# A change to a kernel

A Trainium2 kernel in raw Bass. Each change is traced through the code before it is run; then its result is given, and at the end why.

## The inputs

From the reference program:

~~~python
kernel_name = 'mk_xattn_ffn_d2_seqx_r4_4a14dd'
~~~

The reference program's inputs, by name, type and shape:

~~~text
x: float32 [8, 256, 512]
ctx_1024: float32 [8, 256, 256]
mask_BxS2_bf1: bool [8, 256]
L0_xattn_Wq: float32 [512, 2048]
L0_xattn_Wk: float32 [256, 2048]
L0_xattn_Wv: float32 [256, 2048]
L0_xattn_Wo: float32 [2048, 512]
L0_xattn_gq: float32 [128]
L0_xattn_gk: float32 [128]
L0_ffn_gate_w: float32 [2048, 512]
L0_ffn_gate_b: float32 [2048]
L0_ffn_val_w: float32 [2048, 512]
L0_ffn_val_b: float32 [2048]
L0_ffn_out_w: float32 [512, 2048]
L0_ffn_out_b: float32 [512]
L1_xattn_Wq: float32 [512, 2048]
L1_xattn_Wk: float32 [256, 1024]
L1_xattn_Wv: float32 [256, 1024]
L1_xattn_Wo: float32 [2048, 512]
L1_ffn_lut: float32 [16]
L1_ffn_gate_idx: int32 [1376, 512]
L1_ffn_up_idx: int32 [1376, 512]
L1_ffn_down_idx: int32 [512, 1376]
~~~

## The kernel

This version passes the check below. Parts that the changes do not touch are left out, as marked.

~~~python
from contextlib import ExitStack
import concourse.bass as bass
from concourse import mybir
F32, F16, BF16 = mybir.dt.float32, mybir.dt.float16, mybir.dt.bfloat16
I32, U8 = mybir.dt.int32, mybir.dt.uint8
ALU = mybir.AluOpType
ACT = mybir.ActivationFunctionType
AX = mybir.AxisListType.X
RMAX = bass.bass_isa.ReduceOp.max
RADD = bass.bass_isa.ReduceOp.add
ds = bass.ds
P = 128
T, D = 2048, 512
B, S = 8, 256
C = 256
# ... lines 16 to 18 left out
NT, KD, KC, ST = T // P, D // P, C // P, S // P
# ... lines 20 to 26 left out
HI, LO = 0, 1
ROUND = 12582912.0
MASKED = 1e30
X_UP = 2.0 ** 10
# ... lines 31 to 33 left out
Q_DOWN = 2.0 ** -18
KV_DOWN = 2.0 ** -21
# ... lines 36 to 41 left out
    def sb(self, name, shape, dt=F32):
        return self.enter_context(self.nc.sbuf_tensor(f"{self.stage}_{name}", shape, dt))
# ... lines 44 to 55 left out
def power_scales(dve, link, scale, inverse, greatest):
    bits = scale.bitcast(I32)
# ... lines 58 to 69 left out
def settle(eng, passed):
    eng.sem_inc(passed, 1)
def load_inputs(nc, io, g):
    with Scope(nc, "load") as s:
# ... lines 74 to 80 left out
        s_scale = s.sem("scale")
# ... lines 82 to 91 left out
        def _(act):
# ... lines 93 to 95 left out
            for k in range(KC):
                nc.scalar.activation(g.cT[:, HI, k, :], ctx32[:, k, :], ACT.Copy,
                                     scale=g.ctx_scale[:, 0:1]).then_inc(s_hi, 1)
# ... lines 99 to 132 left out
def normalize_all(nc, g, xT, stage):
    with Scope(nc, stage) as s:
# ... lines 135 to 138 left out
        bank = [s.ps(f"bank{n}", [P, KD, P]) for n in range(2)]
        s_stats, s_aggr, s_var, s_rstd = s.sem("stats"), s.sem("aggr"), s.sem("var"), s.sem("rstd")
        s_passed = s.sem("passed")
# ... lines 142 to 144 left out
        def columns(half, t):
            return xT[:, half, :, ds(t * P, P)]
# ... lines 147 to 153 left out
        def _(dve):
# ... lines 155 to 163 left out
            def center(t, n, free=None):
                if free is not None:
                    dve.wait_ge(s_turned, free)
                nc.vector.tensor_scalar(xn[:, n, :], g.x[:, ds(t, 1), :].rearrange("p a d -> p (a d)"),
                                        mean_var[:, ds(t, 1), 0], rstd[:, ds(t, 1)],
# ... lines 169 to 182 left out
        def _(pe):
            def turn(t, n, free=None):
                pe.wait_ge(s_xn, t + 1)
                if free is not None:
                    pe.wait_ge(s_lo, free)
                for k in range(KD):
                    mm = nc.tensor.transpose(bank[n][:, k, :], xn[:, n, k * P:(k + 1) * P], g.ident32[:, :])
                mm.then_inc(s_turned, 1)
            turn(0, 0)
            turn(1, 1)
            with pe.Fori(1, NT // 2) as i:
                for n in range(2):
                    turn(2 * i + n, n, 2 * i + n - 1)
        @block.scalar
        def _(act):
            with act.Fori(0, NT // 2) as i:
                for n in range(2):
                    act.wait_ge(s_turned, 2 * i + n + 1)
                    settle(act, s_passed)
                    nc.scalar.activation(columns(HI, 2 * i + n), bank[n][:, :, :], ACT.Copy,
                                         scale=X_UP).then_inc(s_hi, 1)
def attention(nc, io, g, layer):
    rms = layer == 0
    KV = HG if rms else HG // 2
    WK = KV * P
    NI = NG * B
    pieces = [KD, KC * WK // 512, KC * WK // 512, HG]
    starts = [sum(pieces[:n]) for n in range(5)]
    NP = starts[4]
    LOOK, PER_LOOK, PER_SPLIT = (4, 3, 4) if rms else (5, 2, 5)
    AHEAD = 1 if rms else 2
    with Scope(nc, f"l{layer}x") as top:
        xT = top.sb("xT", [P, 2, KD, T], F16)
        W = top.sb("W", [P, 2, 2, NP * 512], F16)
# ... lines 217 to 226 left out
        if rms:
            natural = s.sb("natural", [P, 4, HG, P])
            square = s.sb("square", [P, 2, HG, P])
            sums = s.sb("sums", [P, 4, HG])
            variance = s.sb("variance", [P, 4, HG])
            root = s.sb("root", [P, 4, HG])
            rnorm = s.sb("rnorm", [P, 4, HG])
        else:
# ... lines 235 to 241 stand in the diff
        negmax = s.sb("negmax", [P, HG, ST])
        bias = s.sb("bias", [P, HG, ST])
        rowsum = s.sb("rowsum", [P, HG, ST])
        recip = s.sb("recip", [P, HG, ST])
        recip2 = s.sb("recip2", [P, HG, ST])
        proj_ps = [s.ps(f"proj{n}", [P, 512]) for n in range(2)]
        turn_ps = [s.ps(f"turn{n}", [P, 512]) for n in range(2)]
        score_ps = [s.ps(f"score{n}", [P, ST, S]) for n in range(2)]
        out_ps = [s.ps(f"out{n}", [P, 512]) for n in range(2)]
        s_passed = s.sem("passed")
# ... lines 252 to 254 left out
        s_turned, s_qk_hi, s_qk_lo, s_v_hi, s_v_lo = (s.sem(n) for n in ("turned", "qk_hi", "qk_lo", "v_hi", "v_lo"))
        s_score, s_masked, s_max, s_bias, s_exp, s_recip, s_recip2, s_norm = (
            s.sem(n) for n in ("score", "masked", "max", "bias", "exp", "recip", "recip2", "norm"))
        s_pt, s_pt_hi, s_pt_lo, s_att, s_att_hi, s_att_lo, s_y, s_x = (
# ... lines 259 to 261 left out
        PREP = 4 + 4 + 4 + (9 if rms else 6)
        def w_piece(par, part, n, a=0, b=512):
            return W[:, ds(par, 1), part, n * 512 + a:n * 512 + b].rearrange("p a c -> p (a c)")
        def w_q(par, part, k, a=0, b=512):
            return w_piece(par, part, starts[0] + k, a, b)
        def w_kv(par, part, which, k, a=0, b=WK):
# ... lines 268 to 274 stand in the diff
            m = n - 2
            if m < 0:
                m, a = m + NPROJ, a - 1
            if rms:
                if m < 4:
# ... lines 280 to 282 left out
            elif m < 3:
                pe.wait_ge(s_qk_lo, 3 * a + m + 1)
            else:
                pe.wait_ge(s_v_lo, a + 1)
        def xt(part, k, b, tt=None):
            if tt is None:
                return xT[:, part, k, ds(b * S, S)]
            return xT[:, part, k, ds(b * S + tt * P, P)]
        def ct(part, k, b, tt=None):
            if tt is None:
                return g.cT[:, part, k, ds(b * S, S)]
            return g.cT[:, part, k, ds(b * S + tt * P, P)]
        def pe_project(pe, a, b, par, n):
            free_proj(pe, a, n)
            out = proj_ps[n % 2]
            if rms:
                tt = n % 2
                if n < 2:
                    mm = exact_product(pe, out[:, :], lambda p, k: xt(p, k, b, tt), lambda p, k: w_q(par, p, k), KD)
# ... lines 302 to 313 stand in the diff
                                       lambda p, k: ct(p, k, b), KC)
            else:
                for tt in range(ST):
                    mm = exact_product(pe, out[:, tt * WK:(tt + 1) * WK], lambda p, k: ct(p, k, b, tt),
                                       lambda p, k: w_kv(par, p, 2, k), KC)
            mm.then_inc(s_proj, 1)
# ... lines 320 to 326 stand in the diff
                for tt in range(ST):
                    mm = nc.tensor.transpose(turn_ps[n % 2][:, h * S + tt * P:h * S + (tt + 1) * P],
                                             natural[:, 2 * (n // 2) + tt, 2 * (n % 2) + h, :], g.ident32[:, :])
# ... lines 330 to 337 stand in the diff
                                   lambda p, k: qT[:, buf(qT, i), p, h, tt * P:(tt + 1) * P].rearrange("p a c -> p (a c)"),
                                   lambda p, k: kT[:, buf(kT, i), p, h * KV // HG, :].rearrange("p a c -> p (a c)"), 1)
            mm.then_inc(s_score, 1)
        def pe_turn_probs(pe, i, h):
            pe.wait_ge(s_norm, 4 * i + h + 1)
            if rms:
                if h < 2:
                    pe.wait_ge(s_qk_lo, 4 * i + 3 + h)
                else:
                    pe.wait_ge(s_pt_lo, 4 * i + h - 1)
            else:
                pe.wait_ge(s_pt_lo, 4 * i + h - 1)
            for kt in range(ST):
                for qt in range(ST):
# ... lines 352 to 354 left out
        def pe_values(pe, i, pair):
            if pair == 0:
                pe.wait_ge(s_v_lo, (2 if rms else 1) * (i + 1))
            pe.wait_ge(s_x, 2 * i - 1 + pair)
            def product(heads, out, value, prob):
                for ready, parts in ((s_pt_hi, ((HI, HI), (LO, HI))), (s_pt_lo, ((HI, LO),))):
                    pe.wait_ge(ready, 4 * i + heads)
                    mm = exact_product(pe, out, value, prob, ST, ready is s_pt_hi, ready is s_pt_lo, parts)
                return mm
            if rms:
# ... lines 365 to 371 stand in the diff
                             lambda p, k: probsT[:, p, pair, k, :, :].rearrange("p h q -> p (h q)"))
            mm.then_inc(s_att, 1)
        def pe_output(pe, i, tt, par, pairs=(0, 1)):
            def product(pair, first, last, parts):
                return exact_product(pe, out_ps[tt][:, :],
                                     lambda p, k: oT[:, p, 2 * pair + k, tt * P:(tt + 1) * P],
                                     lambda p, k: w_piece(par, p, starts[3] + 2 * pair + k), 2, first, last, parts)
            if 0 in pairs:
                pe.wait_ge(s_att_lo, 2 * i + tt + 1)
                product(0, True, False, ((HI, HI), (HI, LO), (LO, HI)))
            if 1 in pairs:
                pe.wait_ge(s_att_hi, 2 * i + 2)
                product(1, False, False, ((HI, HI), (HI, LO)))
                pe.wait_ge(s_att_lo, 2 * i + 2)
                product(1, False, True, ((LO, HI),)).then_inc(s_y, 1)
        def pe_body(pe, i, parB, bA, parA, new_weights=None):
            a = i + 1
# ... lines 389 to 423 stand in the diff
                pe_scores(pe, i, 2)
                A(0)
                pe_turn_probs(pe, i, 1)
                pe_scores(pe, i, 3)
                A(1)
# ... lines 429 to 439 stand in the diff
                pe_output(pe, i, 1, parB)
        def act_exp(act, i, h, parB):
            act.wait_ge(s_bias, 4 * i + h + 1)
            act.wait_ge(s_pt, 4 * i + h - 1)
            if not rms:
                settle(act, s_passed)
            for qt in range(ST):
                src = score_ps[h % 2][:, qt, :] if rms else masked[:, h % 2, qt, :]
                ins = nc.scalar.activation(probs[:, h % 2, qt, :], src, ACT.Exp, bias=bias[:, h, qt:qt + 1],
                                           scale=g.coef0[:, 0:1] if rms else factor[:, ds(parB, 1), 4],
                                           accum_out=rowsum[:, h, qt:qt + 1])
            ins.then_inc(s_exp, 1)
        def act_square(act, a, n):
            act.wait_ge(s_proj, 6 * a + n + 1)
            act.wait_ge(s_sum, 4 * a + n - 1)
            nc.scalar.activation(square[:, n % 2, :, :].rearrange("p h c -> p (h c)"), proj_ps[n % 2][:, :],
                                 ACT.Square).then_inc(s_square, 1)
        def probsT_of(part, h):
            return probsT[:, part, h // 2, :, h % 2, :]
        def act_probsT(act, i, h):
            act.wait_ge(s_pt, 4 * i + h + 1)
            act.wait_ge(s_att, 2 * i - 1 + h // 2)
            nc.scalar.activation(probsT_of(HI, h), turn_ps[h % 2][:, :].rearrange("p (k q) -> p k q", k=ST),
                                 ACT.Copy).then_inc(s_pt_hi, 1)
        def act_attention(act, i, pair):
            act.wait_ge(s_att, 2 * i + pair + 1)
# ... lines 466 to 474 stand in the diff
                act.wait_ge(s_turned, 4 * a + n + 1)
                act.wait_ge(s_score, 4 * a)
                nc.scalar.activation(qk_part(a, HI, n), turn_ps[n % 2][:, :], ACT.Copy,
                                     scale=1.0 if n < 2 else g.gain[:, 0:1]).then_inc(s_qk_hi, 1)
            else:
                act.wait_ge(s_proj, 4 * a + n + 1)
                if not isinstance(a, int):
# ... lines 482 to 501 stand in the diff
            act.wait_ge(s_prep, PREP * (group + 1))
            if not isinstance(group, int):
                act.wait_ge(s_y, 2 * B * (group - 1) + 2)
            settle(act, s_passed)
            nc.scalar.activation(W[:, ds(par, 1), HI, ds(n * 512, 512)].rearrange("p a c -> p (a c)"),
                                 stage[:, ds(n * 512, 512)], ACT.Copy,
# ... lines 508 to 544 stand in the diff
                if A:
                    act_qk(act, a, 0)
                act_probsT(act, i, 1)
                act_exp(act, i, 3, parB)
                if A:
                    act_qk(act, a, 1)
                    act_qk(act, a, 2)
                act_probsT(act, i, 2)
                act_attention(act, i, 0)
                act_probsT(act, i, 3)
                if A:
                    act_exp(act, a, 0, parA)
                    act_v(act, a, 0)
                act_attention(act, i, 1)
                if A:
                    act_exp(act, a, 1, parA)
                if extra:
                    extra()
        def dve_bias(dve, i, h, b, parB):
            dve.wait_ge(s_score, 4 * i + h + 1)
            if rms:
                nc.vector.tensor_reduce(negmax[:, h, :], score_ps[h % 2][:, :, :], AX, ALU.max,
                                        negate=True).then_inc(s_max, 1)
            else:
                dve.wait_ge(s_exp, 4 * i + h - 1)
                nc.vector.tensor_tensor(masked[:, h % 2, :, :], score_ps[h % 2][:, :, :],
                                        g.mask_add[:, ds(b * S, S)].unsqueeze(1).broadcast_to([P, ST, S]),
                                        ALU.add).then_inc(s_masked, 1)
                dve.wait_ge(s_masked, 4 * i + h + 1)
                nc.vector.tensor_reduce(negmax[:, h, :], masked[:, h % 2, :, :], AX, ALU.max,
                                        negate=True).then_inc(s_max, 1)
            dve.wait_ge(s_max, 4 * i + h + 1)
            dve.wait_ge(s_exp, 4 * i + h - 3)
            nc.vector.tensor_scalar(bias[:, h, :], negmax[:, h, :],
                                    g.coef0[:, 0:1] if rms else factor[:, ds(parB, 1), 4],
                                    None, ALU.mult).then_inc(s_bias, 1)
        def dve_recip(dve, i, h, b):
            dve.wait_ge(s_exp, 4 * i + h + 1)
            dve.wait_ge(s_norm, 4 * i + h - 3)
            if rms:
                nc.vector.reciprocal(recip[:, h, :], rowsum[:, h, :]).then_inc(s_recip, 1)
            else:
                nc.vector.reciprocal(recip2[:, h, :], rowsum[:, h, :]).then_inc(s_recip2, 1)
                dve.wait_ge(s_recip2, 4 * i + h + 1)
                nc.vector.tensor_scalar(recip[:, h, :], recip2[:, h, :], g.any_valid[:, ds(b, 1)], None,
                                        ALU.mult).then_inc(s_recip, 1)
        def dve_sum(dve, a, n, par):
            dve.wait_ge(s_square, 4 * a + n + 1)
            nc.vector.tensor_reduce(sums[:, n, :], square[:, n % 2, :, :], AX, ALU.add).then_inc(s_sum, 1)
            dve.wait_ge(s_sum, 4 * a + n + 1)
            nc.vector.tensor_scalar(variance[:, n, :], sums[:, n, :], factor[:, ds(par, 1), n // 2], EPS,
                                    ALU.mult, ALU.add).then_inc(s_var, 1)
        def dve_natural(dve, a, n, par):
            dve.wait_ge(s_root, 4 * a + n + 1)
            nc.vector.tensor_scalar(rnorm[:, n, :], root[:, n, :], factor[:, ds(par, 1), 2 + n // 2], None,
                                    ALU.mult).then_inc(s_rnorm, 1)
            dve.wait_ge(s_rnorm, 4 * a + n + 1)
            dve.wait_ge(s_turned, 4 * a - 2 + 2 * (n // 2))
            nc.vector.tensor_tensor(natural[:, n, :, :], proj_ps[n % 2][:, :].rearrange("p (h c) -> p h c", h=HG),
                                    rnorm[:, n, :].unsqueeze(2).broadcast_to([P, HG, P]),
                                    ALU.mult).then_inc(s_natural, 1)
        def dve_probsT(dve, i, h):
            dve.wait_ge(s_pt_hi, 4 * i + h + 1)
            nc.vector.tensor_tensor(probsT_of(LO, h), turn_ps[h % 2][:, :].rearrange("p (k q) -> p k q", k=ST),
                                    probsT_of(HI, h), ALU.subtract).then_inc(s_pt_lo, 1)
        def dve_attention(dve, i, pair):
            dve.wait_ge(s_att_hi, 2 * i + pair + 1)
            hp = slice(2 * pair, 2 * pair + 2)
            nc.vector.scalar_tensor_tensor(out=oT[:, LO, hp, :].rearrange("p h q -> p (h q)"), in0=out_ps[pair][:, :],
                                           scalar=ATT_DOWN, in1=oT[:, HI, hp, :].rearrange("p h q -> p (h q)"),
                                           op0=ALU.mult, op1=ALU.subtract).then_inc(s_att_lo, 1)
        def dve_qk(dve, a, n):
            dve.wait_ge(s_qk_hi, QKL * a + n + 1)
            src = turn_ps[n % 2] if rms else proj_ps[n % 2]
# ... lines 619 to 625 stand in the diff
            dve.wait_ge(s_v_hi, NV * a + n + 1)
            nc.vector.scalar_tensor_tensor(out=v_part(a, LO, n), in0=proj_ps[(NPROJ - NV + n) % 2][:, :],
                                           scalar=KV_DOWN, in1=v_part(a, HI, n),
                                           op0=ALU.mult, op1=ALU.subtract).then_inc(s_v_lo, 1)
        def dve_output(dve, i, tt, b, par):
            dve.wait_ge(s_y, 2 * i + tt + 1)
            dve.wait_ge(s_x, 2 * i)
            xt_ = g.x[:, ds(2 * b + tt, 1), :].rearrange("p a d -> p (a d)")
            nc.vector.scalar_tensor_tensor(out=xt_, in0=out_ps[tt][:, :], scalar=factor[:, ds(par, 1), 5],
                                           in1=xt_, op0=ALU.mult, op1=ALU.add).then_inc(s_x, 1)
        def look(dve, group, n):
            dve.wait_ge(s_stage, 64 * (group + 1))
            nc.vector.tensor_reduce(tops[:, ds(n, 1)], stage[:, ds(n * 512, 512)], AX, ALU.max,
                                    apply_absolute_value=True).then_inc(s_look, 1)
        def prepare_scales(dve, group, par):
# ... lines 641 to 653 left out
            def f(n):
                return factor[:, ds(par, 1), n]
            ctx_inv = g.ctx_inv[:, 0:1]
            link(nc.vector.tensor_scalar(f(5), inv4[:, 2:3], ctx_inv, 1.0 / KV_DOWN, ALU.mult, ALU.mult))
            link(nc.vector.tensor_scalar(f(5), f(5), inv4[:, 3:4], None, ALU.mult))
            if rms:
# ... lines 660 to 666 left out
            else:
                link(nc.vector.tensor_scalar(f(6), inv4[:, 0:1], inv4[:, 1:2], None, ALU.mult))
                link(nc.vector.tensor_scalar(f(7), f(6), ctx_inv, 1.0 / KV_DOWN, ALU.mult, ALU.mult))
                link(nc.vector.tensor_scalar(f(4), f(7), 1.0 / Q_DOWN / X_UP / float(P) ** 0.5, None, ALU.mult))
                link(nc.vector.tensor_scalar(f(6), f(6), 1.0, None, ALU.mult))
            settle(dve, s_passed)
        def split_lo(dve, group, par, n, done):
            dve.wait_ge(s_whi, done)
            nc.vector.scalar_tensor_tensor(out=W[:, ds(par, 1), LO, ds(n * 512, 512)].rearrange("p a c -> p (a c)"),
                                           in0=stage[:, ds(n * 512, 512)], scalar=piece_scale[:, ds(n, 1)],
                                           in1=W[:, ds(par, 1), HI, ds(n * 512, 512)].rearrange("p a c -> p (a c)"),
                                           op0=ALU.mult, op1=ALU.subtract).then_inc(s_wlo, 1)
        def dve_body(dve, i, b, parB, bA, parA, extra=None):
            a = i + 1
            A = bA is not None
# ... lines 682 to 732 stand in the diff
                dve_recip(dve, i, 3, b)
                if A:
                    dve_qk(dve, a, 2)
                dve_probsT(dve, i, 2)
                dve_attention(dve, i, 0)
                if A:
                    dve_bias(dve, a, 0, bA, parA)
                dve_probsT(dve, i, 3)
                if A:
                    dve_bias(dve, a, 1, bA, parA)
                    dve_recip(dve, a, 0, bA)
                    dve_v(dve, a, 0)
                dve_attention(dve, i, 1)
                if A:
                    dve_recip(dve, a, 1, bA)
                if extra:
                    extra()
                dve_output(dve, i, 0, b, parB)
                dve_output(dve, i, 1, b, parB)
        def pool_norm(pool, i, h):
            pool.wait_ge(s_recip, 4 * i + h + 1)
            settle(pool, s_passed)
            for qt in range(ST):
# ... lines 756 to 758 left out
        def pool_root(pool, a, n):
            pool.wait_ge(s_var, 4 * a + n + 1)
            nc.gpsimd.tensor_tensor(root[:, n, :], variance[:, n, :], g.minus_half[:, 0:HG],
                                    ALU.pow).then_inc(s_root, 1)
        def pool_body(pool, i, A):
# ... lines 764 to 776 stand in the diff
        def pool_tops(pool, group):
            pool.wait_ge(s_look, NP * (group + 1))
            settle(pool, s_passed)
            nc.gpsimd.partition_all_reduce(all_tops[:, :], tops[:, :], P, RMAX).then_inc(s_tops, 1)
        primed = {"pe": ((s_proj, NPROJ), (s_turned, 4), (s_score, 4), (s_pt, 4), (s_att, 2), (s_y, 2)),
                  "act": ((s_square, 4), (s_pt_hi, 4), (s_qk_hi, QKL), (s_v_hi, NV), (s_exp, 4), (s_att_hi, 2)),
                  "dve": ((s_sum, 4), (s_var, 4), (s_rnorm, 4), (s_natural, 4), (s_qk_lo, QKL), (s_v_lo, NV),
                          (s_pt_lo, 4), (s_att_lo, 2), (s_x, 2), (s_masked, 4), (s_max, 4), (s_bias, 4),
# ... lines 785 to 802 left out
        def _(sp):
            def load(group):
                wq, wk, wv, wo = io["wq"][layer], io["wk"][layer], io["wv"][layer], io["wo"][layer]
                for m, (w, width) in enumerate(((wq, HG * P), (wk, WK), (wv, WK))):
                    rows = KD if m == 0 else KC
                    sp.dma_start(stage[:, starts[m] * 512:starts[m + 1] * 512].rearrange("p (k c) -> p k c", k=rows),
                                 w.rearrange("(k p) n -> p k n", p=P)[:, :, ds(group * width, width)]).then_inc(s_stage, 16)
                sp.dma_start(stage[:, starts[3] * 512:].rearrange("p (k c) -> p k c", k=HG),
                             wo.rearrange("(h p) n -> p h n", p=P)[:, ds(group * HG, HG), :]).then_inc(s_stage, 16)
# ... lines 812 to 817 left out
        def _(pe):
# ... lines 819 to 822 left out
            if rms:
                for n in range(4):
                    pe_turn_qk(pe, 1, n)
            pe_scores(pe, 1, 0)
            pe_scores(pe, 1, 1)
            def body(i, b, parB, bA, parA, _, hg=None):
                pe_body(pe, i, parB, bA, parA, None if hg is None else (hg + 2) * NP)
            groups(pe, body)
        @block.scalar
        def _(act):
# ... lines 833 to 835 left out
            if rms:
                for n in range(4):
                    act_square(act, 1, n)
                act_v(act, 1, 0)
                act_v(act, 1, 1)
            for n in range(QKL):
                act_qk(act, 1, n)
            if not rms:
                act_v(act, 1, 0)
            act_exp(act, 1, 0, 0)
            act_exp(act, 1, 1, 0)
            def body(i, b, parB, bA, parA, extra, hg=None):
                act_body(act, i, parB, bA is not None, parA, extra)
# ... lines 849 to 853 left out
        def _(dve):
# ... lines 855 to 860 left out
            if rms:
                for n in range(4):
                    dve_sum(dve, 1, n, 0)
                    dve_natural(dve, 1, n, 0)
                dve_v(dve, 1, 0)
                dve_v(dve, 1, 1)
            for n in range(QKL):
                dve_qk(dve, 1, n)
            if not rms:
                dve_v(dve, 1, 0)
            for h in range(2):
                dve_bias(dve, 1, h, 0, 0)
            for h in range(2):
                dve_recip(dve, 1, h, 0)
            def body(i, b, parB, bA, parA, extra, hg=None):
                dve_body(dve, i, b, parB, bA, parA, extra)
# ... lines 877 to 886 left out
        def _(pool):
            prime(pool, "pool")
            pool_tops(pool, 0)
            if rms:
                for n in range(4):
                    pool_root(pool, 1, n)
            pool_norm(pool, 1, 0)
            pool_norm(pool, 1, 1)
            def body(i, b, parB, bA, parA, _, hg=None):
                pool_body(pool, i, bA is not None)
            groups(pool, body, prepare=lambda group: pool_tops(pool, group))
def ffn0(nc, io, g):
    MATS = ("gate_wT", "val_wT", "out_wT")
    with Scope(nc, "f0") as s:
        w = s.sb("w", [P, 3, KD * F0], BF16)
        gamma = s.sb("gamma", [P, 4])
        with Scope(nc, "f0w") as q:
            raw = q.sb("raw", [P, 3, KD * F0])
            part = q.sb("part", [P, 3, 4])
# ... lines 906 to 909 left out
            s_part, s_part1, s_sum, s_dve, s_below, s_w = (
                q.sem(n) for n in ("part", "part1", "sum", "dve", "below", "w"))
# ... lines 912 to 926 left out
            def _(dve):
                link = Chain(dve, s_dve)
                def measure(m):
                    for k in range(4):
                        dve.wait_ge(s_load[4 * m + k], 16)
                        nc.vector.tensor_reduce(part[:, m, k:k + 1], raw[:, m, k * F0:(k + 1) * F0], AX, ALU.add,
                                                apply_absolute_value=True).then_inc(s_part, 1)
                    dve.wait_ge(s_part, 4 * m + 4)
                    nc.vector.tensor_reduce(part1[:, m:m + 1], part[:, m, :], AX, ALU.add).then_inc(s_part1, 1)
# ... lines 936 to 980 left out
        turn_ps = [s.ps(f"turn{n}", [P, 8, P], BF16) for n in range(2)]
# ... lines 982 to 987 left out
        s_passed = s.sem("passed")
# ... lines 989 to 996 left out
        def x_tile(t):
            return g.x[:, ds(t - 1, 1), :].rearrange("p a d -> p (a d)")
# ... lines 999 to 1007 left out
        def _(dve):
# ... lines 1009 to 1011 left out
            def input_side(t, done):
                nc.vector.bn_stats(stats[:, :], x_tile(t)).then_inc(s_stats, 1)
                dve.wait_ge(s_stats, t + 1)
                settle(dve, s_passed)
# ... lines 1016 to 1024 left out
                for n in range(2):
                    nc.vector.tensor_scalar(small[:, ds(4 + 2 * (t % 2) + n, 1)] if not isinstance(t, int) else
# ... lines 1027 to 1032 left out
            def fac(t, n):
                return small[:, ds(4 + 2 * (t % 2) + n, 1)]
# ... lines 1035 to 1103 left out
        def _(pool):
            def root(t):
                pool.wait_ge(s_aggr, t + 1)
                settle(pool, s_passed)
# ... lines 1108 to 1125 left out
        def _(act):
            prime(act, "act")
            act.wait_ge(s_magic, 1)
            def xturn(t):
                act.wait_ge(s_xt, t + 1)
                if not isinstance(t, int):
                    act.wait_ge(s_val, 4 * t - 4)
                settle(act, s_passed)
                nc.scalar.activation(xqT[:, ds(t % 2, 1), :, :].rearrange("p a k t -> p (a k t)"),
# ... lines 1135 to 1140 left out
            def rounded(t):
                act.wait_ge(s_hs, t + 1)
                for c in range(4):
                    act.wait_ge(s_hq, 4 * t - 3 + c)
                    nc.scalar.activation(hi_[:, c * 512:(c + 1) * 512], hid[:, c * 512:(c + 1) * 512], ACT.Identity,
                                         bias=magic[:, 0:1], scale=small[:, 10:11]).then_inc(s_hi, 1)
# ... lines 1147 to 1161 left out
        def _(pe):
# ... lines 1163 to 1168 left out
            def up(t):
                pe.wait_ge(s_xqT, t + 1)
                for c in range(4):
                    for m, (bank, ready, free) in enumerate(((gate_ps, s_gate, s_pre), (val_ps, s_val, s_v))):
                        pe.wait_ge(free, 4 * t + c - 1)
                        for k in range(KD):
                            mm = nc.tensor.matmul(bank[c % 2][:, :],
                                                  xqT[:, ds(t % 2, 1), k, :].rearrange("p a t -> p (a t)"),
# ... lines 1177 to 1203 left out
def ffn1(nc, io, g):
    NBLK = T // 512
    with Scope(nc, "f1") as s:
        gu = s.sb("gu", [P, 2, 2 * KD, F1P], F16)
        dn = s.sb("dn", [P, 2, NF, D], F16)
        xT = s.sb("xT", [P, 2, KD, T], F16)
# ... lines 1210 to 1213 left out
        with Scope(nc, "f1w") as q:
            lut = q.sb("lut", [P, LUT])
            lut_hi16 = q.sb("lut_hi16", [P, LUT], F16)
            lut_parts = q.sb("lut_parts", [P, 2, LUT])
            diag = q.sb("diag", [P, 2, LUT, P], F16)
            lut_top = q.sb("lut_top", [P, 1])
            idx = q.sb("idx", [P, 4, CW], I32)
            idx16 = q.sb("idx16", [P, 2, 4, CW], F16)
            hot = q.sb("hot", [P, RING, CW], F16)
            own_hot = q.sb("own_hot", [P, 2, CW], F16)
# ... lines 1224 to 1228 left out
            s_whi, s_alo, s_ahi, s_zero, s_passed = (q.sem(n) for n in ("whi", "alo", "ahi", "zero", "passed"))
# ... lines 1230 to 1232 left out
            def rows_of(r, j):
                return F1 - (NF - 1) * P if isinstance(r, int) and r == LAST and j == rest - 1 else P
            def cols_of(gate_up):
                return CW if gate_up else D
            def target(r, gate_up, part, j):
                if gate_up:
                    return gu[:, part, ds(2 * r + j // 2, 1), (j % 2) * CW:(j % 2 + 1) * CW].rearrange(
                        "p a (h c) -> p (a h) c", h=2)
                return dn[0:rows_of(r, j), part, 4 * (r - GU_ROUNDS) + j, :].rearrange("p (h c) -> p h c", h=2)
            def each_round(eng, body):
                with eng.Fori(0, GU_ROUNDS // 2) as pair:
                    for n in range(2):
                        body(pair * 2 + n, n, True)
# ... lines 1246 to 1248 left out
            def _(sp):
                def load(r, gate_up):
                    for j in (3, 0, 1, 2):
                        if gate_up:
                            src = io["gu_idxT"][ds((2 * r + j // 2) * P, P), (j % 2) * CW:(j % 2 + 1) * CW]
# ... lines 1254 to 1258 left out
                        if not (isinstance(r, int) and r == 0):
                            sp.wait_ge(s_i16, 4 * (r - 1) + (j + 1) % 4 + 1)
                            settle(sp, s_passed)
# ... lines 1262 to 1274 left out
            def _(act):
                act.sem_inc(s_whi, 4)
                act.sem_inc(s_ahi, 2)
                def convert(r, parity, gate_up):
                    cols = cols_of(gate_up)
                    for j in (3, 0, 1, 2):
                        if isinstance(r, int) and r == LAST and j == 3:
# ... lines 1282 to 1309 left out
                for e in range(LUT):
                    nc.scalar.activation(diag[:, LO, e, :], g.ident32[:, :], ACT.Copy,
                                         scale=lut_parts[:, LO, e:e + 1]).then_inc(s_diag, 1)
# ... lines 1313 to 1426 left out
        def _(pe):
            def block_of(i, first=False):
                for f in range(NF):
                    for m, (bank, ready, free) in enumerate(((gate_ps, s_gate, s_silu), (up_ps, s_up, s_hid))):
                        if not (first and f < 2):
                            pe.wait_ge(free, NF * i + f - 1)
                        exact_product(pe, bank[f % 2][:, :], lambda p, k: gu[:, p, m * KD + k, f * P:(f + 1) * P],
                                      lambda p, k: xT[:, p, k, ds(i * 512, 512)], KD).then_inc(ready, 1)
# ... lines 1435 to 1447 left out
        def _(act):
            def block_of(i, first=False):
                for f in range(NF):
# ... lines 1451 to 1453 left out
                    nc.scalar.activation(silu[:, f % 2, :], gate_ps[f % 2][:, :], ACT.Silu,
                                         scale=fac[:, 2:3]).then_inc(s_silu, 1)
# ... lines 1456 to 1487 left out
        def _(sp):
            out = io["out"].rearrange("(t p) d -> p t d", p=P)
            with sp.Fori(0, NT) as t:
                sp.wait_ge(s_x, t + 1)
                sp.dma_start(out[:, ds(t, 1), :], g.x[:, ds(t, 1), :]).then_inc(s_store, 16)
# ... lines 1493 to 1544 left out
~~~

## The check

Each version is built for the chip and then run in the instruction-level simulator with its race detector on. The run must end, and the outputs must be finite and agree with the reference within bounds. A version can fail by a data race, a semaphore race, a deadlock, NaN or inf, wrong values, a read of memory that it has not written, or a refusal by the build. The simulator fills memory that was never written with NaN and refuses most reads of bytes that still belong to an earlier tile.

## Change 1, to the kernel above

~~~diff
--- before.py
+++ after.py
@@ -235,7 +235,7 @@
             masked = s.sb("masked", [P, 2, ST, S])
         qT = s.sb("qT", [P, AHEAD, 2, HG, S], F16)
         kT = s.sb("kT", [P, AHEAD, 2, KV, S], F16)
-        v = s.sb("v", [P, AHEAD, 2, ST, WK], F16)
+        v = s.sb("v", [P, 2, 2, ST, WK], F16)
         probs = s.sb("probs", [P, 2, ST, S])
         probsT = s.sb("probsT", [P, 2, 2, ST, 2, S], F16)
         oT = s.sb("oT", [P, 2, HG, S], F16)
@@ -268,7 +268,7 @@
             base = starts[which] * 512 + k * WK
             return W[:, ds(par, 1), part, base + a:base + b].rearrange("p a c -> p (a c)")
         def buf(t, par):
-            return ds(par % 2, 1) if AHEAD == 2 else ds(0, 1)
+            return ds(par % 2, 1) if AHEAD == 2 or t is v else ds(0, 1)
         NPROJ = 6 if rms else 4
         NQK = 4
         def free_proj(pe, a, n):
@@ -302,12 +302,12 @@
                 else:
                     mm = exact_product(pe, out[:, :], lambda p, k: ct(p, k, b, tt),
                                        lambda p, k: w_kv(par, p, n // 2, k), KC)
-            elif n < 2:
+            elif n in (0, 2):
                 for h in range(2):
-                    c = (2 * n + h) * P
+                    c = (n + h) * P
                     mm = exact_product(pe, out[:, h * S:(h + 1) * S], lambda p, k: w_q(par, p, k, c, c + P),
                                        lambda p, k: xt(p, k, b), KD)
-            elif n == 2:
+            elif n == 1:
                 for h in range(KV):
                     mm = exact_product(pe, out[:, h * S:(h + 1) * S],
                                        lambda p, k: w_kv(par, p, 1, k, h * P, (h + 1) * P),
@@ -320,7 +320,7 @@
         def pe_turn_qk(pe, a, n):
             pe.wait_ge(s_natural, 4 * a + (2 if n < 2 else 4))
             if n < 2:
-                pe.wait_ge(s_pt_lo, 4 * a - 2 + n)
+                pe.wait_ge(s_pt_lo, 4 * a - 1 + n)
             else:
                 pe.wait_ge(s_qk_lo, 4 * a + n - 1)
             for h in range(2):
@@ -330,8 +330,8 @@
             mm.then_inc(s_turned, 1)
         QKL = NQK if rms else 3
         def pe_scores(pe, i, h):
-            if h == 0:
-                pe.wait_ge(s_qk_lo, QKL * i + QKL)
+            if h % 2 == 0:
+                pe.wait_ge(s_qk_lo, QKL * i + QKL - 1 + h // 2)
             pe.wait_ge(s_exp if rms else s_masked, 4 * i + h - 1)
             for tt in range(ST):
                 mm = exact_product(pe, score_ps[h % 2][:, tt, :],
@@ -365,7 +365,7 @@
                 for h in range(2):
                     c = (2 * pair + h) * P
                     mm = product(2 * pair + h + 1, out_ps[pair][:, h * S:(h + 1) * S],
-                                 lambda p, k: v[:, 0, p, k, c:c + P], lambda p, k: probsT[:, p, pair, k, h, :])
+                                 lambda p, k: v[:, buf(v, i), p, k, c:c + P].rearrange("p a c -> p (a c)"), lambda p, k: probsT[:, p, pair, k, h, :])
             else:
                 mm = product(2 * pair + 2, out_ps[pair][:, :],
                              lambda p, k: v[:, buf(v, i), p, k, pair * P:(pair + 1) * P].rearrange("p a c -> p (a c)"),
@@ -389,35 +389,37 @@
             def A(n):
                 if bA is not None:
                     pe_project(pe, a, bA, parA, n)
-            def next_scores():
-                if bA is not None:
-                    pe_scores(pe, a, 0)
-                    pe_scores(pe, a, 1)
             if new_weights is not None:
                 pe.wait_ge(s_wlo, new_weights)
+            def turn(n):
+                if bA is not None:
+                    pe_turn_qk(pe, a, n)
+            def score(h):
+                if bA is not None:
+                    pe_scores(pe, a, h)
             if rms:
                 A(0)
+                A(1)
                 pe_turn_probs(pe, i, 0)
                 pe_scores(pe, i, 2)
-                A(1)
                 pe_turn_probs(pe, i, 1)
                 pe_scores(pe, i, 3)
                 A(2)
+                pe_values(pe, i, 0)
+                A(3)
                 pe_turn_probs(pe, i, 2)
-                A(3)
-                pe_values(pe, i, 0)
+                pe_output(pe, i, 0, parB, (0,))
+                A(4)
                 pe_turn_probs(pe, i, 3)
-                A(4)
+                turn(0)
+                A(5)
                 pe_values(pe, i, 1)
-                if bA is not None:
-                    pe_turn_qk(pe, a, 0)
-                    pe_turn_qk(pe, a, 1)
-                A(5)
-                if bA is not None:
-                    pe_turn_qk(pe, a, 2)
-                    pe_turn_qk(pe, a, 3)
-                pe_output(pe, i, 0, parB)
-                next_scores()
+                turn(1)
+                turn(2)
+                pe_output(pe, i, 0, parB, (1,))
+                turn(3)
+                score(0)
+                score(1)
                 pe_output(pe, i, 1, parB)
             else:
                 pe_turn_probs(pe, i, 0)
@@ -429,11 +431,9 @@
                 A(2)
                 pe_turn_probs(pe, i, 2)
                 pe_values(pe, i, 0)
-                if bA is not None:
-                    pe_scores(pe, a, 0)
+                score(0)
                 pe_turn_probs(pe, i, 3)
-                if bA is not None:
-                    pe_scores(pe, a, 1)
+                score(1)
                 A(3)
                 pe_values(pe, i, 1)
                 pe_output(pe, i, 0, parB)
@@ -466,9 +466,11 @@
             act.wait_ge(s_y, 2 * i)
             nc.scalar.activation(oT[:, HI, 2 * pair:2 * pair + 2, :].rearrange("p h q -> p (h q)"),
                                  out_ps[pair][:, :], ACT.Copy, scale=ATT_DOWN).then_inc(s_att_hi, 1)
+        def is_q(n):
+            return n < 2 if rms else n != 1
         def qk_part(a, part, n):
-            t = qT if n < 2 else kT
-            h = 2 * (n % 2)
+            t = qT if is_q(n) else kT
+            h = 2 * (n % 2) if rms else n if is_q(n) else 0
             return t[:, buf(t, a), part, h:h + 2, :].rearrange("p a h q -> p (a h q)")
         def act_qk(act, a, n):
             if rms:
@@ -482,20 +484,17 @@
                     act.wait_ge(s_score, 4 * a - 4)
                 settle(act, s_passed)
                 nc.scalar.activation(qk_part(a, HI, n), proj_ps[n % 2][:, :], ACT.Copy,
-                                     scale=Q_DOWN if n < 2 else KV_DOWN).then_inc(s_qk_hi, 1)
+                                     scale=Q_DOWN if is_q(n) else KV_DOWN).then_inc(s_qk_hi, 1)
         def v_part(a, part, n):
             if rms:
-                return v[:, 0, part, n, :]
+                return v[:, buf(v, a), part, n, :].rearrange("p a c -> p (a c)")
             return v[:, buf(v, a), part, :, :].rearrange("p a t c -> p (a t c)")
         NV = 2 if rms else 1
         def act_v(act, a, n):
             act.wait_ge(s_proj, NPROJ * a + NPROJ - NV + n + 1)
-            if rms:
-                act.wait_ge(s_att, 2 * a)
-            elif not isinstance(a, int):
+            if not isinstance(a, int):
                 act.wait_ge(s_att, 2 * a - 2)
-            if not rms:
-                settle(act, s_passed)
+            settle(act, s_passed)
             nc.scalar.activation(v_part(a, HI, n), proj_ps[(NPROJ - NV + n) % 2][:, :], ACT.Copy,
                                  scale=KV_DOWN).then_inc(s_v_hi, 1)
         def split_hi(act, group, par, n):
@@ -508,37 +507,35 @@
                                  scale=piece_scale[:, ds(n, 1)]).then_inc(s_whi, 1)
         def act_body(act, i, parB, A, parA, extra=None):
             a = i + 1
-            def next_exps():
-                if A:
+            if rms:
+                if A:
+                    act_square(act, a, 0)
+                    act_square(act, a, 1)
+                act_probsT(act, i, 0)
+                act_probsT(act, i, 1)
+                act_exp(act, i, 2, parB)
+                if A:
+                    act_square(act, a, 2)
+                act_attention(act, i, 0)
+                if A:
+                    act_square(act, a, 3)
+                act_probsT(act, i, 2)
+                act_exp(act, i, 3, parB)
+                if A:
+                    act_v(act, a, 0)
+                act_probsT(act, i, 3)
+                if A:
+                    act_qk(act, a, 0)
+                    act_v(act, a, 1)
+                act_attention(act, i, 1)
+                if A:
+                    act_qk(act, a, 1)
+                    act_qk(act, a, 2)
+                    act_qk(act, a, 3)
                     act_exp(act, a, 0, parA)
                     act_exp(act, a, 1, parA)
-            if rms:
-                if A:
-                    act_square(act, a, 0)
-                act_probsT(act, i, 0)
-                act_exp(act, i, 2, parB)
-                if A:
-                    act_square(act, a, 1)
-                act_probsT(act, i, 1)
-                act_exp(act, i, 3, parB)
-                if A:
-                    act_square(act, a, 2)
-                act_probsT(act, i, 2)
-                if A:
-                    act_square(act, a, 3)
-                act_attention(act, i, 0)
-                act_probsT(act, i, 3)
-                act_attention(act, i, 1)
-                if A:
-                    act_v(act, a, 0)
-                    act_qk(act, a, 0)
-                    act_qk(act, a, 1)
-                    act_v(act, a, 1)
-                    act_qk(act, a, 2)
-                    act_qk(act, a, 3)
                 if extra:
                     extra()
-                next_exps()
             else:
                 act_probsT(act, i, 0)
                 act_exp(act, i, 2, parB)
@@ -619,7 +616,7 @@
             if rms:
                 scale = 1.0 if n < 2 else g.gain[:, 0:1]
             else:
-                scale = Q_DOWN if n < 2 else KV_DOWN
+                scale = Q_DOWN if is_q(n) else KV_DOWN
             nc.vector.scalar_tensor_tensor(out=qk_part(a, LO, n), in0=src[:, :], scalar=scale, in1=qk_part(a, HI, n),
                                            op0=ALU.mult, op1=ALU.subtract).then_inc(s_qk_lo, 1)
         def dve_v(dve, a, n):
@@ -682,51 +679,51 @@
             if rms:
                 if A:
                     dve_sum(dve, a, 0, parA)
+                    dve_natural(dve, a, 0, parA)
+                    dve_sum(dve, a, 1, parA)
+                dve_bias(dve, i, 2, b, parB)
                 dve_probsT(dve, i, 0)
-                dve_bias(dve, i, 2, b, parB)
-                if A:
-                    dve_natural(dve, a, 0, parA)
+                if A:
+                    dve_natural(dve, a, 1, parA)
+                dve_probsT(dve, i, 1)
                 dve_recip(dve, i, 2, b)
                 if A:
-                    dve_sum(dve, a, 1, parA)
-                dve_probsT(dve, i, 1)
+                    dve_sum(dve, a, 2, parA)
+                dve_attention(dve, i, 0)
                 dve_bias(dve, i, 3, b, parB)
                 if A:
-                    dve_natural(dve, a, 1, parA)
-                    dve_sum(dve, a, 2, parA)
+                    dve_natural(dve, a, 2, parA)
+                    dve_sum(dve, a, 3, parA)
                 dve_recip(dve, i, 3, b)
                 dve_probsT(dve, i, 2)
                 if A:
-                    dve_natural(dve, a, 2, parA)
-                    dve_sum(dve, a, 3, parA)
-                dve_attention(dve, i, 0)
-                if A:
                     dve_natural(dve, a, 3, parA)
+                    dve_v(dve, a, 0)
                 dve_probsT(dve, i, 3)
+                if A:
+                    dve_qk(dve, a, 0)
+                    dve_v(dve, a, 1)
                 dve_attention(dve, i, 1)
                 if A:
-                    dve_v(dve, a, 0)
-                    dve_qk(dve, a, 0)
                     dve_qk(dve, a, 1)
-                    dve_v(dve, a, 1)
                     dve_qk(dve, a, 2)
                     dve_qk(dve, a, 3)
-                if extra:
-                    extra()
                 dve_output(dve, i, 0, b, parB)
                 if A:
                     dve_bias(dve, a, 0, bA, parA)
                     dve_bias(dve, a, 1, bA, parA)
                     dve_recip(dve, a, 0, bA)
                     dve_recip(dve, a, 1, bA)
+                if extra:
+                    extra()
                 dve_output(dve, i, 1, b, parB)
             else:
                 dve_bias(dve, i, 2, b, parB)
                 dve_probsT(dve, i, 0)
+                dve_bias(dve, i, 3, b, parB)
+                dve_recip(dve, i, 2, b)
                 if A:
                     dve_qk(dve, a, 0)
-                dve_recip(dve, i, 2, b)
-                dve_bias(dve, i, 3, b, parB)
                 dve_probsT(dve, i, 1)
                 if A:
                     dve_qk(dve, a, 1)
@@ -764,13 +761,12 @@
             a = i + 1
             if rms and A:
                 pool_root(pool, a, 0)
+                pool_root(pool, a, 1)
             pool_norm(pool, i, 2)
             if rms and A:
-                pool_root(pool, a, 1)
                 pool_root(pool, a, 2)
+                pool_root(pool, a, 3)
             pool_norm(pool, i, 3)
-            if rms and A:
-                pool_root(pool, a, 3)
             if A:
                 pool_norm(pool, a, 0)
                 pool_norm(pool, a, 1)
~~~

### Trace

1. Hunks in order.
 - `v` gets two buffers in both layers. `buf` follows.
 - `pe_project`, non-rms: pieces become q01, k, q23, v.
 - `pe_turn_qk`: wait on `s_pt_lo` raised by one.
 - `pe_scores`: split wait on `s_qk_lo`.
 - `pe_values`, rms: indexes `v` by `buf(v, i)`.
 - `pe_body`: rms reordered, with `pe_output(i, 0)` split by pair.
 - `is_q`, `qk_part`, `act_qk`, `dve_qk`: new piece order.
 - `v_part`, `act_v`: rms waits `s_att >= 2a-2` and settles.
 - `act_body`, `dve_body`, `pool_body`: rms reordered. Non-rms DVE moves `dve_bias(i,3)` and `dve_recip(i,2)` ahead of `dve_qk(a,0)`.

2. Space. In rms `WK`=512, so `v` grows from 4096 to 8192 B per partition.
 - Stage tensors: xT 32768, W (`NP`=12) 49152, stage 24576, natural 8192, square 4096, qT 4096, kT 4096, v 8192, probs 4096, probsT 8192, oT 4096. Sum 151552.
 - Globals visible by use: x 32768, cT 16384, mask_add 8192 if F32, ident32 512. Sum 57856.
 - Total 209408 against about 208 KiB (the Trainium skill's SBUF page, after the descriptor scratch). That leaves about 3400 B.
 - Visible small tensors (sums, variance, root, rnorm, negmax, bias, factor, tops) come to well under 1 KiB. Some allocations are left out, so this is close but shows no overflow. Non-rms `v` already had two buffers.

3. Do the new `v` accesses have legal shapes? `v[:, buf(v, i), p, k, c:c + P]` is [P,1,128], flattened to [P,128]. `v_part` is [P,1,512], flattened to [P,512]. `qT` and `kT` in rms still get `ds(0, 1)`. These shapes match the old ones.

4. Can `act_v(a)` overwrite a live `v`? Buffer a%2 was last read by `pe_values(a-2, 1)`, whose count is 2(a-2)+2 = 2a-2, exactly the wait. For a=3 that is 4. For an int `a` the wait is skipped, but in a body ACT has already passed `act_attention(i, 0)`, which waits 2i+1 = 2a-1. In the prologue a=1 has no earlier reader. The LO half follows `s_v_hi`. Reads wait `s_v_lo >= 2(i+1)`, both halves of item i.

5. Non-rms piece order. n=0 gives c=0,128; n=2 gives c=256,384; `qk_part` maps n=0 to h=0, n=2 to h=2, n=1 to kT h=0. Scales follow `is_q`. `pe_scores` h=0 waits 3i+2 (q01 and k), h=2 waits 3i+3 (q23). For i=1 these are 5 and 6; priming 3 plus prologue 3 gives 6. Banks: n=2 reuses proj 0 after `s_qk_lo` 3a+1, which still names piece 0.

6. rms scores. n=0 holds q heads 0,1 and n=2 holds k heads 0,1, so 4i+3 covers h=0,1. h=2 waits 4i+4, covering q23 and k23. Score banks: h=0 waits `s_exp` 4a-1, the exp of (i,2); h=1 waits 4a, the exp of (i,3). Single qT/kT are rewritten only after `s_score >= 4a`, all four scores of i.

7. Turn banks. TP2 uses turn 0 and its LO is `s_pt_lo` 4i+3. `turn(0)` waits 4a-1 = 4i+3. TP3 uses turn 1 and `turn(1)` waits 4a = 4i+4. The old waits were one short of this, but then `pe_values(i,1)` came first with its wait 4i+4; now turn 0 precedes it, and the raised number carries the order. Prologue a=1: waits 3 and 4 against 4 primed. `turn(2)` and `turn(3)` wait `s_qk_lo` 4a+1 and 4a+2. The next TP0 and TP1 wait 4i+3 and 4i+4 on the same semaphore.

8. Split output. The first part writes `out_ps[0]` after `s_att_lo >= 2i+1`, so both readers of `pe_values(i,0)` are done. TP3, turns, projections and `pe_values(i,1)` in between use turn, proj and `out_ps[1]` banks. The Trainium skill's PSUM page says a first matmul clears bits over its own bank and quadrants only, so the open group in `out_ps[0]` survives. The second part starts with `False` and ends with `True`. `pe_values` pair 1 waits `s_x >= 2i`, freeing `out_ps[1]`. `act_attention` waits `s_y >= 2i`, so oT of i-1 is fully read.

9. rms cycle check, middle trip i=5, a=6.
 - PE A0 and A1 wait `v_lo` 11 and 12, done in the previous body. ACT squares 0 and 1 follow. DVE sum0, Pool root0, DVE natural0, sum1 follow.
 - TP0, SC2, TP1, SC3 need norms and exps of (5,0),(5,1), `s_qk_lo` 24: all earlier. DVE bias2, probsT0 need SC2 and ACT probsT0. natural1 needs root1, which Pool now runs before norm2.
 - ACT exp2, then DVE recip2, then Pool norm2. A2 needs natural0. ACT square2, DVE sum2. PE V0 needs `pt_lo` 22, already issued by DVE probsT1. ACT and DVE att0 follow.
 - A3 needs natural1. ACT square3 comes after att0. DVE bias3, then natural2 with root2 after norm2, then sum3.
 - TP2 needs norm2; ACT probsT2, exp3; DVE recip3, probsT2, natural3. Pool root3 precedes norm3, needing only sum3.
 - O0 first part, A4 (natural2), ACT v0, DVE v0. TP3 needs norm3. turn0 needs naturals 0,1 and `pt_lo` 23. ACT probsT3, qk0. A5 needs natural3; ACT v1. V1 needs `pt_lo` 24, and DVE issues probsT3 before qk0. No loop.

10. Tail of that trip. turn1, then ACT att1 before qk1, and DVE att1 before qk1: V1 precedes turn1, so att1 can finish. turn2 needs qk0. O0 second part needs att1 only. turn3 needs DVE qk1. score0 needs DVE qk2; score1 has no further qk wait. DVE `dve_output(i,0)` needs `s_y` 2i+1, issued before the scores. bias(a,0), exp, bias(a,1), exp, recips follow.

11. Does moving `extra` block anything? ACT runs it after both exps, whose biases DVE issues before its own `extra`. PE waits for `s_wlo` only at a later body start. Scheduling helpers are left out, but the move puts more prior work ahead of `extra` and no printed wait in that work needs it.

12. Slots in the new rms order: square n waits `s_sum` 4a+n-1, freeing slot n%2. natural n waits `s_turned` 4a-2 or 4a, the previous pair of turns. exp2 and exp3 wait `s_pt` 4i+1 and 4i+2. probsT pairs wait `s_att` 2i-1 and 2i. A2 to A5 reuse proj banks after the naturals; `free_proj` for these is partly left out.

13. Non-rms DVE: `dve_bias(i,3)` before `dve_qk(a,0)` needs SC3. PE before it has TP0, SC2, A0, TP1. A0 needs qk_lo of the previous item, SC3 needs `s_masked` 4i+2. Neither needs `dve_qk(a,0)`. ACT exp2 needs bias2 and TP0 only.

14. Last trip: with A false the rms PE list is TP0, SC2, TP1, SC3, V0, TP2, O0 part, TP3, V1, O0 part, O1; DVE and ACT keep matching order.

15. Weighing: no fault found. The riskiest access is turn 0 written before `pe_values(i,1)`, closed by `pe.wait_ge(s_pt_lo, 4 * a - 1 + n)`. Residual risk is SBUF space and the left-out group scheduling. The forecast is that the version passes.

Verdict before the run: it passes the check (chance of passing: 85 in 100).

### Result

The version passed the check.

## Why change 1 passed

A near version failed with a data race:

~~~text
PsumBankConflict: PSUM bank conflict (core 0): PE WRITE(l0x_turn0) and the earlier DVE READ(l0x_turn0) both use PSUM bank 2, partitions 0-31, and nothing orders them: the earlier instruction is DVE instruction #175 and engine PE is only synchronized with DVE instructions through #174.
Prior Instruction I-3738 : DVE TensorTensor wait:S[l0x_pt_hi]>=R[DVE_tmp_3667] out=[dt.float16@l0x_probsT_set+3072:[[4096, 128], [512, 2], [1, 256]]] in=[dt.float32@l0x_turn0_set:[[512, 128], [1, 512]], dt.float16@l0x_probsT_set+1024:[[4096, 128], [512, 2], [1, 256]]] op=AluOpType.subtract  update:S[l0x_pt_lo]++1
[cut]
~~~

From that version to this one:

~~~diff
--- before.py
+++ after.py
@@ -321,5 +321,5 @@
             pe.wait_ge(s_natural, 4 * a + (2 if n < 2 else 4))
             if n < 2:
-                pe.wait_ge(s_pt_lo, 4 * a - 2 + n)
+                pe.wait_ge(s_pt_lo, 4 * a - 1 + n)
             else:
                 pe.wait_ge(s_qk_lo, 4 * a + n - 1)
~~~

The easiest place to break was the turn bank. The new `pe_body` issues `turn(0)` right after `pe_turn_probs(pe, i, 3)`, before `pe_values(pe, i, 1)`. In the old order `pe_values(pe, i, 1)` came first, and its `s_pt_lo` wait at 4i+4 covered every probsT reader of both turn banks.

Now `turn(0)` must itself wait for DVE's `dve_probsT(dve, i, 2)`, which reads `turn_ps[0]` and raises `s_pt_lo` to 4i+3 (four are primed once, before item 1, and each item adds four). With a = i+1, `pe.wait_ge(s_pt_lo, 4 * a - 1 + n)` gives 4i+3 for n=0 and 4i+4 for n=1, exactly the last reader of each bank.

The near version kept `4 * a - 2 + n`, which is 4i+2 for n=0: one short. Its message shows that gap: PE WRITE(l0x_turn0) against the DVE subtract that reads `l0x_turn0` and updates `l0x_pt_lo`, with PE synchronized through DVE #174 and the reader being #175. The rule comes from the message and from the Trainium skill's PSUM page: two engines on one bank and quadrant need an order.

On a chip. No chip run of this version is shown, and a pass in the simulator leaves that open.

The trace in hindsight. The forecast was right. Step 7 decided it: it derives 4i+3 and 4i+4 and names the lost cover of `pe_values(i,1)`. Step 2 rested on left-out allocations and steps 11 and 12 on left-out scheduling and `free_proj` lines; the pass settles space, build and ordering for the simulator only. Step 9's order of probsT3 before qk0 on DVE holds in the printed body.

To carry over. When a reorder moves a PSUM writer ahead of an instruction whose wait had covered the bank's last reader, recount the writer's own wait against that reader's increment.
